# A change to a kernel

A Trainium2 kernel in Tile for eight cores. Each change is traced through the code before it is run; then its result is given, and at the end why.

## The inputs

From the reference program:

~~~python
kernel_name = 'mk_rec_standalone_d1_rec_r8_5ce131'
_drawn_inputs = setup_float32
def setup_float32(seed: int=0):
    np.random.seed(seed)
    _w = jnp.asarray
    def _rec_inputs():
        import jax
        import jax.numpy as jnp
        _rk = jax.random.key(0)
        r_inputs = -0.00171016 + 1.00035 * jax.random.normal(jax.random.fold_in(_rk, 1), (512, 40, 32), jnp.float32)
        return r_inputs
    r_inputs = _rec_inputs()
    def _L0_rec_setup():
        import jax, jax.numpy as jnp
        import numpy as np
        B, F0, K = (256, 40, 32)
        CIN_SIZE = [200, 200]
        def _cin(inputs, params):
            Bb, F0_, Kk = inputs.shape
            res = inputs
            outs = []
            for wq, wk, wv, cw in params:
                x0_wk = inputs * wk
                x0_wv = inputs * wv
                xi_wq = res * wq
                phi = jnp.einsum('bfk,bgk->bkfg', x0_wk, xi_wq)
                alpha = jax.nn.softmax(phi, axis=2)
                x = alpha * jnp.transpose(x0_wv, (0, 2, 1))[:, :, :, None]
                x = x.reshape(Bb, Kk, -1)
                out = jnp.einsum('bkc,cj->bjk', x, cw[0])
                outs.append(out)
                res = out
            cat = jnp.concatenate(outs, axis=1)
            return cat.sum(axis=-1)
        key = jax.random.key(0)
        ks = jax.random.split(key, 1 + 4 * len(CIN_SIZE))
        field_num = [F0] + CIN_SIZE
        d = {'inputs': jax.random.normal(ks[0], (B, F0, K), dtype=jnp.float32)}
        for i in range(len(CIN_SIZE)):
            d[f'wq{i}'] = jax.random.normal(ks[1 + 4 * i], (1, field_num[i], K), dtype=jnp.float32) * 0.05
            d[f'wk{i}'] = jax.random.normal(ks[2 + 4 * i], (1, F0, K), dtype=jnp.float32) * 0.05
            d[f'wv{i}'] = jax.random.normal(ks[3 + 4 * i], (1, F0, K), dtype=jnp.float32) * 0.05
            lim = (6.0 / (F0 * field_num[i] + field_num[i + 1])) ** 0.5
            d[f'cw{i}'] = jax.random.uniform(ks[4 + 4 * i], (1, F0 * field_num[i], field_num[i + 1]), minval=-lim, maxval=lim, dtype=jnp.float32)
        return d
    _L0_rec_all = _L0_rec_setup()
    _L0_rec_in = {k: v for k, v in _L0_rec_all.items() if k in ('wq0', 'wk0', 'wv0', 'cw0', 'wq1', 'wk1', 'wv1', 'cw1')}
    del _L0_rec_all
    return {'r_inputs': r_inputs, 'L0_rec_wq0': _L0_rec_in['wq0'], 'L0_rec_wk0': _L0_rec_in['wk0'], 'L0_rec_wv0': _L0_rec_in['wv0'], 'L0_rec_cw0': _L0_rec_in['cw0'], 'L0_rec_wq1': _L0_rec_in['wq1'], 'L0_rec_wk1': _L0_rec_in['wk1'], 'L0_rec_wv1': _L0_rec_in['wv1'], 'L0_rec_cw1': _L0_rec_in['cw1']}
def setup_float32(seed=0):
    import zlib
    import numpy as np
    out = dict(_drawn_inputs(seed))
    spreads = {}
    factors = {'L0_rec_wq0': 8.0, 'L0_rec_wk0': 8.0, 'L0_rec_wq1': 64.0, 'L0_rec_wk1': 64.0}
    for name, (base, spread) in spreads.items():
        noise = np.random.default_rng([zlib.crc32(name.encode()), seed]).standard_normal(out[name].shape)
        drawn = base * np.exp(spread * noise) if base else spread * noise
        out[name] = jnp.asarray(drawn.astype(out[name].dtype))
    for name, factor in factors.items():
        out[name] = (out[name] * factor).astype(out[name].dtype)
    return out
def setup_inputs():
    return {k: jnp.asarray(v).astype(jnp.bfloat16) for k, v in setup_float32(0).items()}
~~~

## The kernel

This version passes the check below. Parts that the changes do not touch are left out, as marked.

~~~python
import numpy as np
import concourse.bass as bass
import concourse.tile as tile
from concourse import mybir
BF = mybir.dt.bfloat16
F32 = mybir.dt.float32
AF = mybir.ActivationFunctionType
OP = mybir.AluOpType
AX = mybir.AxisListType
def input_shard_spec():
    return {"r_inputs": (("core_a", "core_b", "hbm"), None, None)}
def _consts():
    p = np.arange(128)
    kk = np.arange(16)
    c32 = np.arange(32)
    c16 = np.arange(16)
    cols = {}
    cols["I"] = np.eye(128)
    cols["mkk"] = np.repeat((p[:, None] % 16 == kk[None, :]), 10, axis=1)
    cols["mk16"] = (p[:, None] % 16 == kk[None, :])
    cols["m8"] = (np.arange(40)[None, :] % 8 == p[:, None] // 16)
    cols["SA"] = (p[:, None] % 32 == p[None, :] % 32)
    cols["SB"] = (p[:, None] % 8 == p[None, :] % 8)
    cols["SC"] = (p[:, None] % 8 == p[None, :] % 8) & (p[:, None] < 96)
    for u in range(2):
        cols[f"dK{u}"] = (c32[None, :] == u * 16 + p[:, None] % 16)
# ... lines 27 to 32 stand in the diff
        arrs.append(a.astype(np.float32))
        off += a.shape[1]
    tb = np.concatenate(arrs, axis=1)
    f = {}
    f["mfj"] = (p[:, None] // 32 == np.arange(4)[None, :])
    f["sgn"] = np.where((p[:, None] // 16) % 2 == 1, -1.0, 1.0)
    f["sC"] = (p[:, None] % 32 == c16[None, :])
    fn, fa, off = {}, [], 0
    for n, a in f.items():
        fn[n] = (off, a.shape[1])
        fa.append(a.astype(np.float32))
        off += a.shape[1]
    return names, tb, fn, np.concatenate(fa, axis=1)
def kernel(tc, ins, outs):
# ... lines 47 to 49 left out
    V, S, T, G = nc.vector, nc.scalar, nc.tensor, nc.gpsimd
    Q = nc.sync
    x = ins["r_inputs"]
    out = outs[0]
    cn, ctab, fn, ftab = _consts()
    ctab_d = nc.inline_tensor(ctab.astype(ml_dtypes.bfloat16), name="ctab")
    ftab_d = nc.inline_tensor(ftab, name="ftab")
    def v(t, off, *dims, p0=0, pn=None):
        base = t[:]
        ps, pc = base.ap[0]
        pn = pc - p0 if pn is None else pn
        return bass.AP(base.tensor, base.offset + p0 * ps + off, [[ps, pn]] + [list(q) for q in dims])
    def d(t, off, *dims):
        base = t[:]
        return bass.AP(base.tensor, base.offset + off, [list(q) for q in dims])
    with contextlib.ExitStack() as es:
        P = lambda name, bufs, **kw: es.enter_context(tc.tile_pool(name=name, bufs=bufs, **kw))
        cp = P("cp", 1)
        hp = P("hp", 2)
        qp = P("qp", 2)
        ep = P("ep", 1)
        dp = P("dp", 1, space=bass.MemoryType.DRAM)
        big = P("big", 3, space=bass.MemoryType.PSUM)
        pa = P("pa", 1, space=bass.MemoryType.PSUM)
        pb = P("pb", 1, space=bass.MemoryType.PSUM)
        def bankA():
# ... lines 76 to 81 stand in the diff
        S.preload_act_table_set("natural_log_exp_and_others")
        ct = cp.tile([128, ctab.shape[1]], BF, name="ct")
        ft = cp.tile([128, ftab.shape[1]], F32, name="ft")
# ... lines 85 to 90 stand in the diff
        def CB(n, *dims):
            a = C(n)
            return bass.AP(a.tensor, a.offset, [list(a.ap[0])] + [list(q) for q in dims])
        def F(n, j=0, w=1):
# ... lines 95 to 110 stand in the diff
        cw1b = cp.tile([80, 20, 200], BF, name="cw1b")
        vsel = [cp.tile([128, 8, 192], BF, name=f"vsel{i}") for i in range(2)]
        dB = cp.tile([128, 32 * 160], BF, name="dB")
        qn = cp.tile([128, 32, 40], BF, name="qn")
        qbb = cp.tile([128, 32, 4, 8], BF, name="qbb")
        mine = cp.tile([128, 400], BF, name="mine")
        C0 = (0, 3, 6, 7)
        cw0 = ins["L0_rec_cw0"]
        cw1 = ins["L0_rec_cw1"]
        G.memset(cw0b[96:128, :, :], 0.0)
# ... lines 121 to 126 left out
        Bd = dp.tile([8, 40, 200], BF, name="Bd")
        G.dma_start(out=d(Bd, 0, [200, 40], [8000, 8], [1, 200]), in_=d(cw0, 6400, [8000, 40], [200, 8], [1, 200]))
        for c in range(4):
            o, n = (0, 600) if c < 3 else (400, 200)
            G.dma_start(out=v(cw0b, o, [1, n], p0=32 * c, pn=32),
                        in_=d(Bd, C0[c] * 200 + o, [2000, 4], [8000, 8], [1, n]))
        Vd = dp.tile([4, 4, 40, 128], BF, name="Vd")
        Wd = dp.tile([4, 4, 4, 4, 384], BF, name="Wd")
        Qd = [dp.tile([8, 128, 200], BF, name=f"Qd{h}") for h in range(4)]
        Rd = [dp.tile([128, 200], BF, name=f"Rd{q}") for q in range(16)]
# ... lines 137 to 164 stand in the diff
            wqp = bankA()
            for gh in range(2):
                for kh in range(2):
                    T.matmul(wqp[:, kh * 200 + gh * 100:kh * 200 + gh * 100 + 100], lhsT=v(wqd, (gh * 2 + kh) * 128, [1, 128]),
                             rhs=C("I", 0, 100)[:, 0:100], start=True, stop=True)
            wq1r = cp.tile([128, 400], BF, name="wq1r")
            V.tensor_copy(wq1r[:], wqp[:, 0:400])
            wt["wq1r"] = wq1r
        st = {}
        def vload(h0, n):
            for h in range(h0, h0 + n):
                vn = hp.tile([80, 2, 16, 8], BF, name="vn")
                V.tensor_tensor(v(vn, 0, [128, 2], [1, 8], [8, 16]), v(xn, h * 256, [16, 2], [32, 8], [1, 16]),
                                v(wn, 64, [16, 2], [0, 8], [1, 16]), OP.mult)
                Q.dma_start(out=d(Vd, h * 20480, [128, 80], [10240, 2], [1, 128]), in_=vn[:])
            for c in range(4):
                Q.dma_start(out=d(Wd, c * 24576 + h0 * 1536, [384, n * 4], [6144, 4], [1, 384]),
                            in_=d(Vd, h0 * 20480 + C0[c] * 128, [5120, n * 4], [1280, 4], [1, 384]))
        def vread(h):
            vxa = hp.tile([128, 4, 10, 128], BF, name="vxa", bufs=1)
            for i in range(4):
                Q.dma_start(out=v(vxa, i * 1280, [1, 1280]), in_=d(Vd, h * 20480 + i * 5120, [1280, 4], [0, 32], [1, 1280]))
            vxb = hp.tile([128, 4, 384], BF, name="vxb", bufs=1)
# ... lines 188 to 196 stand in the diff
                    kh, b2 = divmod(i, 2)
                    T.matmul(xi[32 * i:32 * i + 32, g * 40:g * 40 + 40], lhsT=v(xd, (g * 2 + kh) * 128, [1, 32]),
                             rhs=C("I", 0, 80)[:, b2 * 40:b2 * 40 + 40], start=True, stop=True, skip_group_check=True)
            xr = hp.tile([128, 32, 40], BF, name="xr", bufs=4)
            q0 = hp.tile([128, 32, 40], BF, name="q0", bufs=1)
            a0s = hp.tile([128, 8, 40], BF, name="a0s", bufs=1)
            a1d = hp.tile([128, 8, 40, 2], BF, name="a1d", bufs=4)
            def amake(l):
                tmp = hp.tile([128, 8, 40], F32, name="atmp", bufs=1)
                V.tensor_tensor(tmp[:], v(xi, 0, [40, 8], [1, 40]), v(wks, l * 40, [0, 8], [1, 40]), OP.mult)
# ... lines 207 to 215 left out
            for u in range(2):
                L = big.tile([128, 2, 512], F32, name="big")
                for w in range(16):
                    g, i = divmod(u * 16 + w, 4)
                    kh, b2 = divmod(i, 2)
# ... lines 221 to 227 left out
            for i in range(4):
                for fj in range(4):
                    T.matmul(ab[32 * fj:32 * fj + 32, i * 80:i * 80 + 80], lhsT=C("I")[:, 32 * i:32 * i + 32],
                             rhs=v(a0s, fj * 10, [40, 8], [1, 10]), start=True, stop=True, skip_group_check=True)
            aB = hp.tile([128, 8, 4, 10], BF, name="aB", bufs=1)
            V.tensor_copy(v(aB, 0, [10, 4], [40, 8], [1, 10]), v(ab, 0, [80, 4], [10, 8], [1, 10]))
            st["xr", h], st["a1d", h] = xr, a1d
            st["e0", h] = (ep.tile([128, 4, 10, 128], BF, name="e0a", bufs=2), ep.tile([128, 4, 3, 128], BF, name="e0b", bufs=2))
            for hh in range(2):
                V.tensor_tensor(v(dB, hh * 2560, [160, 16], [10, 16], [1, 10]), v(aB, hh * 160, [10, 16], [0, 16], [1, 10]),
                                CB("mkk", [0, 16], [10, 16], [1, 10]), OP.mult)
                V.tensor_scalar(v(qn, hh * 640, [1, 640]), v(q0, hh * 640, [1, 640]), 0.0, None, OP.max)
# ... lines 240 to 248 stand in the diff
            if u < 4:
                i = u
                for j in range(2):
                    for w in range(2):
                        blk = (hh * 4 + j * 2 + w) * 4 + i
                        for fj in range(4):
                            T.matmul(v(L, j * 512 + w, [32, 10], [2, 16], p0=32 * fj, pn=32),
                                     lhsT=v(qn, blk * 40, [1, 32], p0=32 * fj, pn=32),
                                     rhs=v(dB, blk * 160, [1, 10], [10, 16], p0=32 * fj, pn=32),
                                     start=True, stop=True, skip_group_check=True)
                S.activation(v(e0a, i * 1280 + hh * 4, [2, 2], [8, 160], [1, 2]), v(L, 0, [512, 2], [2, 160], [1, 2]), AF.Exp)
            else:
                for i in range(4):
                    for g in range(4):
                        blk = (hh * 4 + g) * 4 + i
                        for c in range(4):
                            T.matmul(v(L, i * 256 + g, [64, 3], [4, 16], p0=32 * c, pn=32), lhsT=v(qbb, blk * 32, [1, 32]),
                                     rhs=v(dB, blk * 160 + C0[c], [1, 3], [10, 16]), start=True, stop=True, skip_group_check=True)
                S.activation(v(e0b, hh * 4, [384, 4], [8, 48], [1, 4]), v(L, 0, [256, 4], [4, 48], [1, 4]), AF.Exp)
# ... lines 268 to 331 stand in the diff
                T.matmul(pp[32 * h:32 * h + 16, 0:200], lhsT=C(f"sb{i % 2}"), rhs=o0[:, i, :], start=(i == 0), stop=(i == 3))
            V.tensor_copy(mine[32 * h:32 * h + 16, 0:200], pp[32 * h:32 * h + 16, 0:200])
        def l1pre(q):
            h, ql = divmod(q, 4)
            a1d, xr = st["a1d", h], st["xr", h]
            d1 = qp.tile([128, 2, 40, 16], BF, name="d1")
            V.tensor_tensor(v(d1, 0, [16, 80], [2, 8], [1, 2]), v(a1d, ql * 160, [2, 80], [0, 8], [1, 2]),
# ... lines 339 to 362 stand in the diff
            for f5 in range(5):
                for b2 in range(2):
                    for t in range(4):
                        T.matmul(sp[32 * t:32 * t + 32, 0:200], lhsT=C(f"dK{b2}"),
                                 rhs=v(e1, (t * 2 + b2) * 1000 + f5 * 200, [1, 200]),
                                 start=(f5 == 0 and b2 == 0), stop=(f5 == 4 and b2 == 1), skip_group_check=True)
            st["sp", q] = sp
        def l1r(q):
            sp = st["sp", q]
            S.activation(sp[:, 0:200], sp[:, 0:200], AF.Ln)
            r1 = qp.tile([128, 200], BF, name="r1")
            S.activation(r1[:], sp[:, 0:200], AF.Exp, scale=-1.0)
            Q.dma_start(out=d(Rd[q], 0, [200, 8], [1600, 16], [1, 200]), in_=r1[:])
            rr = qp.tile([128, 8, 200], BF, name="rr")
            Q.dma_start(out=v(rr, 0, [1, 1600]), in_=d(Rd[q], 0, [0, 8], [1600, 16], [1, 1600]))
            st["rr", q] = rr
        def l1norm(q):
            h, ql = divmod(q, 4)
            e1, rr, vs = st["e1", q], st["rr", q], vsel[q % 2]
            V.tensor_tensor(v(vs, 0, [192, 8], [40, 5], [1, 8]), v(st["xr", h], ql * 320, [40, 8], [8, 5], [1, 8]),
                            v(wt["wv1m"], 0, [40, 8], [8, 5], [1, 8]), OP.mult)
            for t in range(4):
                V.tensor_tensor(v(e1, t * 2000, [1000, 2], [200, 5], [1, 200]), v(e1, t * 2000, [1000, 2], [200, 5], [1, 200]),
                                v(rr, t * 400, [200, 2], [0, 5], [1, 200]), OP.mult)
        def l1k(q):
            h, ql = divmod(q, 4)
            e1, vs = st["e1", q], vsel[q % 2]
            kp = pa.tile([128, 512], F32, name="pa")
            for f5 in range(4):
                for kh in range(2):
                    for b in range(4):
                        blk = b // 2 * 4 + kh * 2 + b % 2
                        T.matmul(kp[32 * b:32 * b + 32, 0:200], lhsT=v(vs, blk * 192 + f5 * 32, [1, 32]),
                                 rhs=v(e1, blk * 1000 + f5 * 200, [1, 200]),
                                 start=(f5 == 0 and kh == 0), stop=(f5 == 3 and kh == 1), skip_group_check=True)
            for kh in range(2):
                for b in range(4):
                    blk = b // 2 * 4 + kh * 2 + b % 2
                    T.matmul(kp[32 * b:32 * b + 32, 200:400], lhsT=v(vs, blk * 192 + 160, [1, 32]),
                             rhs=v(e1, blk * 1000 + 800, [1, 200]),
                             start=(kh == 0), stop=(kh == 1), skip_group_check=True)
            xs = qp.tile([128, 2, 200], BF, name="xs")
# ... lines 405 to 416 stand in the diff
            seq = [[("a", c) for c in range(50) if c % 4 == i] + [("b", c) for c in range(20) if c % 4 == i] for i in range(4)]
            for n in range(max(len(s) for s in seq)):
                for i in range(4):
                    if n >= len(seq[i]):
                        continue
                    ty, c = seq[i][n]
                    if ty == "a":
                        lhsT, rhs = v(xa, c, [50, 16]), cw1a[:, c, :]
                    else:
# ... lines 426 to 526 stand in the diff
~~~

## The check

Each version is built for the chip and then run in the instruction-level simulator with its race detector on. The run must end, and the outputs must be finite and agree with the reference within bounds. A version can fail by a data race, a semaphore race, a deadlock, NaN or inf, wrong values, a read of memory that it has not written, or a refusal by the build. The simulator fills memory that was never written with NaN and refuses most reads of bytes that still belong to an earlier tile. Tile gives a tile its slot at its first write; tiles of one tag take their slots in the order in which the code first writes them, while other ready work may be reordered; a deadlock over slots is found when the kernel is built.

## Change 1, to the kernel above

~~~diff
--- before.py
+++ after.py
@@ -27,6 +27,10 @@
     for b2 in range(2):
         cols[f"sb{b2}"] = (c16[None, :] == (p[:, None] % 8) * 2 + b2)
     cols["Z"] = np.zeros((128, 32))
+    for g in range(8):
+        cols[f"Q{g}"] = (p[:, None] == c32[None, :] % 16 * 8 + g) * np.where(c32 >= 16, -1.0, 1.0)[None, :]
+    for b in range(4):
+        cols[f"R{b}"] = (p[:, None] % 64 // 16 == b) & (p[:, None] % 16 == p[None, :] % 16)
     names, arrs, off = {}, [], 0
     for n, a in cols.items():
         names[n] = (off, a.shape[1])
@@ -76,6 +80,8 @@
             return pa.tile([128, 512], F32, name="pa")
         def bankB():
             return pb.tile([128, 512], F32, name="pb")
+        def bankL2():
+            return big.tile([128, 2, 512], F32, name="big")
         def bankL():
             t = big.tile([128, 2, 512], F32, name="big")
             return t[:, 0, :]
@@ -85,6 +91,7 @@
         xn = cp.tile([80, 32, 32], BF, name="xn")
         wn = cp.tile([80, 5, 32], BF, name="wn")
         wqn = cp.tile([100, 2, 32], BF, name="wqn")
+        NC1 = cn["SA"][0]
         def C(n, p0=0, pn=128):
             o, w = cn[n]
             return ct[p0:p0 + pn, o:o + w]
@@ -95,16 +102,15 @@
             o, _ = fn[n]
             return ft[:, o + j:o + j + w]
         Q.dma_start(out=xn[:, 0:8, :], in_=d(x, 0, [32, 80], [2560, 8], [1, 32]))
-        S.dma_start(out=ct[:], in_=ctab_d[:])
-        Q.dma_start(out=wn[0:40, 0, :], in_=ins["L0_rec_wk0"][0, :, :])
-        S.dma_start(out=wn[0:40, 1, :], in_=ins["L0_rec_wq0"][0, :, :])
-        Q.dma_start(out=ft[:], in_=ftab_d[:])
-        S.dma_start(out=wn[0:40, 3, :], in_=ins["L0_rec_wk1"][0, :, :])
-        Q.dma_start(out=wn[0:40, 2, :], in_=ins["L0_rec_wv0"][0, :, :])
-        S.dma_start(out=wn[0:40, 4, :], in_=ins["L0_rec_wv1"][0, :, :])
+        S.dma_start(out=wn[0:40, 0, :], in_=ins["L0_rec_wk0"][0, :, :])
+        Q.dma_start(out=ct[:, 0:NC1], in_=ctab_d[:, 0:NC1])
+        S.dma_start(out=ft[:], in_=ftab_d[:])
+        Q.dma_start(out=wn[0:40, 1, :], in_=ins["L0_rec_wq0"][0, :, :])
+        S.dma_start(out=wn[0:40, 2, :], in_=ins["L0_rec_wv0"][0, :, :])
         Q.dma_start(out=wn[40:80, 2, :], in_=ins["L0_rec_wv0"][0, :, :])
         S.dma_start(out=wqn[:], in_=d(ins["L0_rec_wq1"], 0, [32, 100], [3200, 2], [1, 32]))
-        Q.dma_start(out=xn[:, 8:32, :], in_=d(x, 16 * 1280, [32, 80], [2560, 24], [1, 32]))
+        S.dma_start(out=wn[0:40, 3, :], in_=ins["L0_rec_wk1"][0, :, :])
+        S.dma_start(out=wn[0:40, 4, :], in_=ins["L0_rec_wv1"][0, :, :])
         cw0a = cp.tile([128, 10, 200], BF, name="cw0a")
         cw0b = cp.tile([128, 3, 200], BF, name="cw0b")
         cw1a = cp.tile([128, 50, 200], BF, name="cw1a")
@@ -137,28 +143,40 @@
         Xd = [dp.tile([16, 64, 200], BF, name=f"Xd{h}") for h in range(4)]
         wt = {}
         def weights0():
-            wd = hp.tile([40, 4, 2, 8, 16], BF, name="wd", tag="xd", bufs=1)
+            wd = hp.tile([40, 2, 2, 8, 16], BF, name="wd", bufs=1)
             V.tensor_copy(v(wd, 0, [128, 4], [16, 8], [1, 16]), v(wn, 0, [16, 4], [0, 8], [1, 16], pn=40))
-            V.tensor_copy(v(wd, 512, [128, 4], [16, 8], [1, 16]), v(wn, 96, [16, 4], [0, 8], [1, 16], pn=40))
             wis = bankA()
-            for wi, w in enumerate((0, 2)):
-                for i in range(4):
-                    kh, b2 = divmod(i, 2)
-                    T.matmul(wis[32 * i:32 * i + 32, wi * 40:wi * 40 + 40], lhsT=v(wd, (w * 2 + kh) * 128, [1, 32]),
-                             rhs=C("I", 0, 40)[:, 0:40], start=True, stop=True, skip_group_check=True)
+            for i in range(4):
+                kh, b2 = divmod(i, 2)
+                T.matmul(wis[32 * i:32 * i + 32, 0:40], lhsT=v(wd, kh * 128, [1, 32]),
+                         rhs=C("I", 0, 40)[:, 0:40], start=True, stop=True, skip_group_check=True)
             wks = cp.tile([128, 2, 40], F32, name="wks")
-            V.tensor_scalar(wks[:], v(wis, 0, [40, 2], [1, 40]), F("sgn"), None, OP.mult)
+            V.tensor_scalar(wks[:, 0, :], wis[:, 0:40], F("sgn"), None, OP.mult)
             wps = bankB()
-            for w in (1, 3):
-                for kh in range(2):
-                    T.matmul(wps[:, (w * 2 + kh) * 40:(w * 2 + kh) * 40 + 40], lhsT=v(wd, (w * 2 + kh) * 128, [1, 128]),
-                             rhs=C("I", 0, 40)[:, 0:40], start=True, stop=True)
+            for kh in range(2):
+                T.matmul(wps[:, kh * 40:kh * 40 + 40], lhsT=v(wd, (2 + kh) * 128, [1, 128]),
+                         rhs=C("I", 0, 40)[:, 0:40], start=True, stop=True)
             wq0s = cp.tile([128, 2, 2, 40], BF, name="wq0s")
-            V.tensor_scalar(wq0s[:], v(wps, 80, [40, 2], [0, 2], [1, 40]), F("sgn"), None, OP.mult)
+            V.tensor_scalar(wq0s[:], v(wps, 0, [40, 2], [0, 2], [1, 40]), F("sgn"), None, OP.mult)
+            wt.update(wks=wks, wq0s=wq0s)
+        def weights2():
+            wks = wt["wks"]
+            wd = hp.tile([40, 2, 2, 8, 16], BF, name="wd", bufs=1)
+            V.tensor_copy(v(wd, 0, [128, 4], [16, 8], [1, 16]), v(wn, 96, [16, 4], [0, 8], [1, 16], pn=40))
+            wis = bankA()
+            for i in range(4):
+                kh, b2 = divmod(i, 2)
+                T.matmul(wis[32 * i:32 * i + 32, 0:40], lhsT=v(wd, kh * 128, [1, 32]),
+                         rhs=C("I", 0, 40)[:, 0:40], start=True, stop=True, skip_group_check=True)
+            V.tensor_scalar(wks[:, 1, :], wis[:, 0:40], F("sgn"), None, OP.mult)
+            wps = bankB()
+            for kh in range(2):
+                T.matmul(wps[:, kh * 40:kh * 40 + 40], lhsT=v(wd, (2 + kh) * 128, [1, 128]),
+                         rhs=C("I", 0, 40)[:, 0:40], start=True, stop=True)
             wv1m = cp.tile([128, 2, 2, 2, 40], BF, name="wv1m")
             for g in range(2):
-                V.tensor_tensor(wv1m[:, g], v(wps, 240, [40, 2], [0, 2], [1, 40]), CB("m8", [0, 2], [0, 2], [1, 40]), OP.mult)
-            wt.update(wks=wks, wq0s=wq0s, wv1m=wv1m)
+                V.tensor_tensor(wv1m[:, g], v(wps, 0, [40, 2], [0, 2], [1, 40]), CB("m8", [0, 2], [0, 2], [1, 40]), OP.mult)
+            wt.update(wv1m=wv1m)
         def weights1():
             wqd = hp.tile([100, 2, 2, 16, 8], BF, name="wqd", tag="xd", bufs=1)
             V.tensor_copy(v(wqd, 0, [128, 4], [8, 16], [1, 8]), v(wqn, 0, [16, 4], [1, 16], [0, 8]))
@@ -188,9 +206,11 @@
             Q.dma_start(out=v(vxb, 0, [1, 1536]), in_=d(Wd, h * 1536, [6144, 16], [0, 8], [1, 1536]))
             st["vx", h] = vxa, vxb
         def prep(h, first=False, steady=False):
-            wks, wq0s = wt["wks"], wt["wq0s"]
             xd = hp.tile([80, 8, 2, 8, 16], BF, name="xd", tag="xd", bufs=1)
             V.tensor_copy(v(xd, 0, [128, 16], [16, 8], [1, 16]), v(xn, h * 256, [16, 16], [0, 8], [1, 16]))
+            if first:
+                yield
+            wks, wq0s = wt["wks"], wt["wq0s"]
             xi = bankB() if steady else bankA()
             for g in range(8):
                 for i in range(4):
@@ -240,9 +260,9 @@
                 for fj in range(4):
                     V.tensor_scalar(v(qbb, hh * 512 + fj * 8, [32, 16], [1, 8]), v(q0, hh * 640 + 32, [40, 16], [1, 8]),
                                     F("mfj", fj), 0.0, OP.mult, OP.max)
+            yield
             if first:
                 amake(1)
-            yield
         def l0unit(h, hh, u):
             e0a, e0b = st["e0", h]
             L = big.tile([128, 2, 512], F32, name="big")
@@ -268,64 +288,102 @@
         def l0rest(h, first=False):
             e0a, e0b = st["e0", h]
             vxa, vxb = st["vx", h]
-            wq1r = wt["wq1r"]
-            bk = bankL if first else bankB
             r0 = hp.tile([128, 2, 512], BF, name="r0", bufs=1)
-            for ty in range(2):
-                sp = bk() if ty else bankB()
-                nf = 10 if ty == 0 else 3
-                for f in range(nf):
-                    m = C("SA") if ty == 0 else C("SC" if f < 2 else "SB")
-                    src = v(e0a, f * 128, [1280, 4], [1, 128]) if ty == 0 else v(e0b, f * 128, [384, 4], [1, 128])
-                    T.matmul(v(sp, 0, [1, 512]), lhsT=m, rhs=src, start=(f == 0), stop=(f == nf - 1), skip_group_check=True)
-                    if f in (2, 5) and ty == 0:
-                        yield
-                yield
-                S.activation(v(sp, 0, [1, 512]), v(sp, 0, [1, 512]), AF.Ln)
-                S.activation(r0[:, ty, :], v(sp, 0, [1, 512]), AF.Exp, scale=-1.0)
             def norm(i):
                 V.tensor_tensor(e0a[:, i], e0a[:, i], v(r0, i * 128, [0, 10], [1, 128]), OP.mult)
                 V.tensor_tensor(e0a[:, i], e0a[:, i], vxa[:, i], OP.mult)
+            def normb():
+                V.tensor_tensor(e0b[:], e0b[:], v(r0, 512, [128, 4], [0, 3], [1, 128]), OP.mult)
+                V.tensor_tensor(e0b[:], e0b[:], v(vxb, 0, [384, 4], [1, 384]), OP.mult)
+            def inv(sp, o, n):
+                S.activation(v(sp, 0, [1, n]), v(sp, 0, [1, n]), AF.Ln)
+                S.activation(v(r0, o, [1, n]), v(sp, 0, [1, n]), AF.Exp, scale=-1.0)
+            def sumb(sp):
+                for f in range(3):
+                    T.matmul(v(sp, 0, [1, 512]), lhsT=C("SC" if f < 2 else "SB"), rhs=v(e0b, f * 128, [384, 4], [1, 128]),
+                             start=(f == 0), stop=(f == 2), skip_group_check=True)
             o0 = hp.tile([128, 4, 200], BF, name="o0", bufs=1)
             qs = hp.tile([128, 4, 2, 200], BF, name="qs", bufs=1)
             Os = {}
-            def contract(i, n0, n1):
-                i2, w = divmod(i, 2)
-                if n0 == 0 and w == 0:
-                    Os[i2] = bk() if i2 else bankB()
-                O = Os[i2]
-                for n in range(n0, n1):
+            def contract(n0, n1):
+                for nn in range(n0, n1):
+                    i, n = divmod(nn, 13)
+                    i2, w = divmod(i, 2)
+                    if n == 0 and w == 0:
+                        Os[i2] = bankL() if i2 and first else bankB()
+                    O = Os[i2]
                     l, r = (e0a[:, i, n, :], cw0a[:, n, :]) if n < 10 else (e0b[:, i, n - 10, :], cw0b[:, n - 10, :])
                     T.matmul(v(O, w * 200, [1, 200]), lhsT=l, rhs=r, start=(n == 0), stop=(n == 12), skip_group_check=True)
-                if n1 == 13 and w == 1:
-                    V.tensor_copy(o0[:, 2 * i2:2 * i2 + 2, :], v(O, 0, [200, 2], [1, 200]))
-                    qq = hp.tile([128, 2, 200], BF, name="qq", bufs=1)
-                    V.tensor_tensor(qq[:], o0[:, 2 * i2:2 * i2 + 2, :], v(wq1r, i2 * 200, [0, 2], [1, 200]), OP.mult)
-                    V.tensor_scalar(v(qs, i2 * 800, [400, 2], [1, 200]), qq[:], 0.0, None, OP.max)
-                    V.tensor_scalar(v(qs, i2 * 800 + 200, [400, 2], [1, 200]), qq[:], -1.0, 0.0, OP.mult, OP.max)
-                    Q.dma_start(out=d(Qd[h], i2 * 102400, [200, 128], [25600, 4], [1, 200]), in_=v(qs, i2 * 800, [200, 4], [1, 200]))
-                    Q.dma_start(out=v(st["q1", h], 0, [1, 1600], p0=64 * i2, pn=64), in_=d(Qd[h], i2 * 102400, [1600, 64], [1, 1600]))
-            st["q1", h] = hp.tile([128, 8, 200], BF, name="q1")
-            norm(0)
-            V.tensor_tensor(e0b[:], e0b[:], v(r0, 512, [128, 4], [0, 3], [1, 128]), OP.mult)
-            yield
-            V.tensor_tensor(e0b[:], e0b[:], v(vxb, 0, [384, 4], [1, 384]), OP.mult)
-            norm(1)
-            yield
-            norm(2)
-            contract(0, 0, 7)
-            yield
-            contract(0, 7, 13)
-            yield
-            norm(3)
-            contract(1, 0, 7)
-            yield
-            contract(1, 7, 13)
-            yield
-            for i in (2, 3):
-                contract(i, 0, 7)
-                yield
-                contract(i, 7, 13)
+                    if n == 12 and w == 1:
+                        V.tensor_copy(o0[:, 2 * i2:2 * i2 + 2, :], v(O, 0, [200, 2], [1, 200]))
+                        qq = hp.tile([128, 2, 200], BF, name="qq", bufs=2)
+                        V.tensor_tensor(qq[:], o0[:, 2 * i2:2 * i2 + 2, :], v(wq1r, i2 * 200, [0, 2], [1, 200]), OP.mult)
+                        if first:
+                            Os["q", i2] = qq
+                            continue
+                        V.tensor_scalar(v(qs, i2 * 800, [400, 2], [1, 200]), qq[:], 0.0, None, OP.max)
+                        V.tensor_scalar(v(qs, i2 * 800 + 200, [400, 2], [1, 200]), qq[:], -1.0, 0.0, OP.mult, OP.max)
+                        Q.dma_start(out=d(Qd[h], i2 * 102400, [200, 128], [25600, 4], [1, 200]), in_=v(qs, i2 * 800, [200, 4], [1, 200]))
+                        Q.dma_start(out=v(q1, 0, [1, 1600], p0=64 * i2, pn=64), in_=d(Qd[h], i2 * 102400, [1600, 64], [1, 1600]))
+            st["q1", h] = q1 = hp.tile([128, 8, 200], BF, name="q1")
+            if first:
+                us = [(h, hh, u) for u in range(5) for hh in range(2)]
+                for u in us[:4]:
+                    l0unit(*u)
+                for i in range(4):
+                    sp = (bankA, bankB)[i % 2]()
+                    for f in range(10):
+                        T.matmul(sp[:, 0:128], lhsT=C("SA"), rhs=e0a[:, i, f, :], start=(f == 0), stop=(f == 9))
+                    inv(sp, i * 128, 128)
+                    norm(i)
+                    if i < 3:
+                        for u in us[4 + 2 * i:6 + 2 * i]:
+                            l0unit(*u)
+                sp = bankA()
+                sumb(sp)
+                inv(sp, 512, 512)
+                normb()
+                weights1()
+                wq1r = wt["wq1r"]
+                contract(0, 52)
+                for gp in range(2):
+                    L = bankL2()
+                    for g4 in range(4):
+                        for i in range(4):
+                            T.matmul(L[32 * i:32 * i + 32, g4 // 2, g4 % 2 * 200:g4 % 2 * 200 + 200], lhsT=C(f"Q{gp * 4 + g4}"),
+                                     rhs=Os["q", i // 2][:, i % 2, :], start=True, stop=True, skip_group_check=True)
+                    S.activation(v(q1, gp * 800, [400, 2], [1, 400]), v(L, 0, [512, 2], [1, 400]), AF.Relu)
+                yield
+            else:
+                wq1r = wt["wq1r"]
+                sp = bankB()
+                for f in range(10):
+                    T.matmul(sp[:], lhsT=C("SA"), rhs=v(e0a, f * 128, [1280, 4], [1, 128]), start=(f == 0), stop=(f == 9))
+                    if f in (2, 5):
+                        yield
+                yield
+                inv(sp, 0, 512)
+                norm(0)
+                sp = bankB()
+                sumb(sp)
+                yield
+                inv(sp, 512, 512)
+                norm(1)
+                normb()
+                yield "idle"
+                norm(2)
+                contract(0, 9)
+                yield
+                contract(9, 18)
+                yield
+                norm(3)
+                contract(18, 26)
+                yield
+                contract(26, 35)
+                yield
+                contract(35, 44)
+                yield
+                contract(44, 52)
                 yield
             pp = bankB()
             for i in range(4):
@@ -339,24 +397,75 @@
                             CB("mk16", [0, 80], [2, 8], [1, 2]), OP.mult)
             st["d1", q] = d1
             st["e1", q] = ep.tile([128, 2, 4, 5, 200], BF, name="e1", bufs=3)
-        def l1pair(q, n):
+        def l1pair(q, n, gs=None):
             h, ql = divmod(q, 4)
             q1, d1, e1 = st["q1", h], st["d1", q], st["e1", q]
             def lmm(o, g, i, f5):
                 T.matmul(o, lhsT=v(d1, g * 640 + f5 * 128, [1, 128], p0=32 * i, pn=32),
                          rhs=v(q1, (ql * 2 + g) * 200, [1, 200], p0=32 * i, pn=32), start=True, stop=True, skip_group_check=True)
-            Ls = [big.tile([128, 2, 512], F32, name="big") for _ in range(2)]
-            for f in range(2):
+            Ls = [bankL2() for _ in range(2)]
+            for f in range(2 if gs is None else 1):
                 for i in range(4):
-                    g, f5 = (n // 2, n % 2 * 2 + f) if n < 4 else (f, 4)
+                    g, f5 = (n // 2, n % 2 * 2 + f) if n < 4 else (f if gs is None else gs, 4)
                     lmm(Ls[i // 2][:, i % 2, f * 200:f * 200 + 200], g, i, f5)
             for j in range(2):
                 if n < 4:
                     S.activation(v(e1, n // 2 * 4000 + j * 2000 + n % 2 * 400, [1000, 2], [1, 400]),
                                  v(Ls[j], 0, [512, 2], [1, 400]), AF.Exp)
-                else:
+                elif gs is None:
                     S.activation(v(e1, j * 2000 + 800, [1000, 2], [4000, 2], [1, 200]),
                                  v(Ls[j], 0, [512, 2], [200, 2], [1, 200]), AF.Exp)
+                else:
+                    S.activation(v(e1, gs * 4000 + j * 2000 + 800, [1000, 2], [1, 200]),
+                                 v(Ls[j], 0, [512, 2], [1, 200]), AF.Exp)
+        def tailS(g):
+            e1 = st["e1", 15]
+            sp = (bankA, bankB)[g]()
+            for f5 in range(5):
+                for b2 in range(2):
+                    for t in (2 * g, 2 * g + 1):
+                        T.matmul(sp[32 * t:32 * t + 32, 0:200], lhsT=C(f"dK{b2}"),
+                                 rhs=v(e1, (t * 2 + b2) * 1000 + f5 * 200, [1, 200]),
+                                 start=(f5 == 0 and b2 == 0), stop=(f5 == 4 and b2 == 1), skip_group_check=True)
+            st["tsp", g] = sp
+        def tailR(g):
+            sp = st["tsp", g]
+            S.activation(sp[64 * g:64 * g + 64, 0:200], sp[64 * g:64 * g + 64, 0:200], AF.Ln)
+            if g == 0:
+                st["tr1"] = qp.tile([128, 200], BF, name="r1")
+                st["trr"] = qp.tile([128, 8, 200], BF, name="rr")
+            r1, rr = st["tr1"], st["trr"]
+            S.activation(r1[64 * g:64 * g + 64, :], sp[64 * g:64 * g + 64, 0:200], AF.Exp, scale=-1.0)
+            L = bankL2()
+            for b in range(4):
+                T.matmul(L[:, b // 2, b % 2 * 200:b % 2 * 200 + 200], lhsT=C(f"R{b}", 64 * g, 64), rhs=r1[64 * g:64 * g + 64, :],
+                         start=True, stop=True, skip_group_check=True)
+            S.copy(v(rr, g * 800, [400, 2], [1, 400]), v(L, 0, [512, 2], [1, 400]))
+        def tailN(g):
+            e1, rr = st["e1", 15], st["trr"]
+            for t in (2 * g, 2 * g + 1):
+                V.tensor_tensor(v(e1, t * 2000, [1000, 2], [200, 5], [1, 200]), v(e1, t * 2000, [1000, 2], [200, 5], [1, 200]),
+                                v(rr, t * 400, [200, 2], [0, 5], [1, 200]), OP.mult)
+        def tailK(g):
+            e1, vs = st["e1", 15], vsel[1]
+            xa, xb = st["xa"]
+            kp = (bankA, bankB)[g]()
+            for part in range(2):
+                fr = range(4) if part == 0 else (4,)
+                for kh in range(2):
+                    for f5 in fr:
+                        for b in (2 * g, 2 * g + 1):
+                            blk = b // 2 * 4 + kh * 2 + b % 2
+                            T.matmul(kp[32 * b:32 * b + 32, part * 200:part * 200 + 200],
+                                     lhsT=v(vs, blk * 192 + (160 if part else f5 * 32), [1, 32]),
+                                     rhs=v(e1, blk * 1000 + f5 * 200, [1, 200]),
+                                     start=(f5 == fr[0] and kh == 0), stop=(f5 == fr[-1] and kh == 1), skip_group_check=True)
+            xs = qp.tile([128, 2, 200], BF, name="xs")
+            V.tensor_copy(xs[64 * g:64 * g + 64], kp[64 * g:64 * g + 64, 0:400].rearrange("p (a b) -> p a b", a=2))
+            for b in (2 * g, 2 * g + 1):
+                eng = (Q, S)[b % 2]
+                eng.dma_start(out=v(xa, (12 + b) * 50, [1, 50]), in_=v(xs, 0, [50, 4], [1, 50], p0=32 * b, pn=32))
+                eng.dma_start(out=v(xb, (12 + b) * 20, [1, 20]), in_=v(xs, 200, [20, 10], [1, 20], p0=32 * b, pn=8))
         def l1S(q):
             e1 = st["e1", q]
             sp = pa.tile([128, 512], F32, name="pa")
@@ -405,12 +514,19 @@
             V.tensor_copy(xs[:], kp[:, 0:400].rearrange("p (a b) -> p a b", a=2))
             for a in range(2):
                 Q.dma_start(out=d(Xd[h], ql * 4 * 12800 + a * 6400, [12800, 4], [1, 6400]), in_=xs[:, a, :])
-        def fin(h):
+        def finload(h, nb):
             xa = hp.tile([128, 16, 50], BF, name="xa", bufs=1)
             xb = hp.tile([80, 16, 20], BF, name="xb", bufs=1)
-            Q.dma_start(out=v(xa, 0, [50, 16], [1, 50]), in_=d(Xd[h], 0, [50, 128], [12800, 16], [1, 50]))
-            Q.dma_start(out=v(xb, 0, [20, 16], [1, 20]), in_=d(Xd[h], 6400, [20, 80], [12800, 16], [1, 20]))
-            yield
+            Q.dma_start(out=v(xa, 0, [50, nb], [1, 50]), in_=d(Xd[h], 0, [50, 128], [12800, nb], [1, 50]))
+            Q.dma_start(out=v(xb, 0, [20, nb], [1, 20]), in_=d(Xd[h], 6400, [20, 80], [12800, nb], [1, 20]))
+            st["xa"] = xa, xb
+        def fin(h):
+            if h < 3:
+                finload(h, 16)
+                yield "idle"
+                yield "idle"
+                yield "idle"
+            xa, xb = st["xa"]
             fp = bankB()
             for i in range(4):
                 T.matmul(fp[32 * i:32 * i + 32, 0:200], lhsT=C("Z"), rhs=cw1a[:, 0, :], start=True, stop=False, skip_group_check=True)
@@ -426,101 +542,143 @@
                         lhsT, rhs = v(xb, c, [20, 16]), cw1b[:, c, :]
                     T.matmul(fp[32 * i:32 * i + 16, 0:200], lhsT=lhsT, rhs=rhs, start=False, stop=(n == len(seq[i]) - 1),
                              skip_group_check=True)
-                if n % 6 == 5:
+                if n in (8,):
                     yield
             yield
             fs = hp.tile([128, 200], F32, name="fs", bufs=1)
             V.tensor_copy(fs[:], fp[:, 0:200])
             f2 = bankB()
-            T.matmul(f2[32 * h:32 * h + 16, 0:200], lhsT=F("sC", 0, 16), rhs=fs[:], start=True, stop=True)
-            V.tensor_copy(mine[32 * h:32 * h + 16, 200:400], f2[32 * h:32 * h + 16, 0:200])
+            o = 32 * h if h < 3 else 0
+            T.matmul(f2[o:o + 16, 0:200], lhsT=F("sC", 0, 16), rhs=fs[:], start=True, stop=True)
+            if h < 3:
+                V.tensor_copy(mine[o:o + 16, 200:400], f2[o:o + 16, 0:200])
+            else:
+                V.tensor_copy(mine2[:], f2[0:16, 0:200])
         B = []
+        LU = {(0, 2): 1, (4, 4): 2, (8, 4): 3}
+        def warm(n=3):
+            t = bankB()
+            for _ in range(n):
+                T.matmul(t[:, 0:400], lhsT=C("I"), rhs=cw1a[:, 0:2, :], start=True, stop=True)
         def bstep():
             while B:
                 try:
-                    next(B[0])
+                    if next(B[0]) == "idle":
+                        warm()
                     return
                 except StopIteration:
                     B.pop(0)
+            warm()
         def run(g):
             for _ in g:
                 pass
         def units(h):
             return [(h, hh, u) for hh in range(2) for u in range(5)]
+        g0 = prep(0, True)
+        next(g0)
         weights0()
         vload(0, 1)
         vread(0)
-        run(prep(0, True))
-        for u in units(0):
-            l0unit(*u)
-        weights1()
-        run(l0rest(0, True))
+        Q.dma_start(out=ct[:, NC1:], in_=ctab_d[:, NC1:])
+        Q.dma_start(out=xn[:, 8:32, :], in_=d(x, 16 * 1280, [32, 80], [2560, 24], [1, 32]))
+        next(g0)
+        next(g0)
+        r0g = l0rest(0, True)
+        next(r0g)
+        weights2()
+        run(g0)
+        run(r0g)
+        l1pre(0)
         run(prep(1))
-        for u in units(1):
-            l0unit(*u)
         vload(1, 3)
-        vread(1)
-        r1g = l0rest(1)
-        for _ in range(6):
-            next(r1g)
-        def late(h):
-            vread(h)
+        def after(h, g, load=False):
+            if load:
+                vread(h)
             while ("u", h) not in st:
-                yield
-            yield from l0rest(h)
-        def after(h, g):
-            while ("u", h) not in st:
-                yield
+                yield "idle"
             yield from g
         def loadw():
             for n in range(5):
                 G.dma_start(out=v(cw1a, n * 2000, [1, 2000]), in_=d(cw1, n * 2000, [10000, 128], [1, 2000]))
                 yield
             G.dma_start(out=v(cw1b, 0, [1, 4000]), in_=d(cw1, 32 * 40000, [4000, 80], [1, 4000]))
-        B.extend([prep(2, steady=True), r1g, after(2, prep(3, steady=True)), late(2), late(3), fin(0), fin(1)])
         lw = loadw()
+        next(lw)
+        def rest(h):
+            yield from l0rest(h)
+        mine2 = cp.tile([16, 200], BF, name="mine2")
+        for h in range(1, 4):
+            B.append(after(h, rest(h), True))
+            if h < 3:
+                B.append(prep(h + 1, steady=True))
+        B.extend([fin(0), fin(1)])
+        us = []
         with tc.manual_schedule(engines={mybir.EngineType.PE, mybir.EngineType.Activation}):
-            us = []
             for q in range(16):
-                l1pre(q)
-                if 3 <= q < 9:
+                if q:
+                    l1pre(q)
+                if 1 <= q < 7:
                     next(lw, None)
                 for s in range(5):
-                    l1pair(q, s)
+                    if q < 15:
+                        l1pair(q, s)
+                    elif s == 2:
+                        l1pair(q, 4, 0)
+                    else:
+                        l1pair(q, (0, 1, 0, 2, 3)[s])
                     if s == 0 and q > 0:
                         l1S(q - 1)
                         if q > 1:
                             l1norm(q - 2)
                     elif s == 3 and q > 1:
                         l1k(q - 2)
-                    else:
+                    elif q < 15:
                         bstep()
+                        if q in (1, 2, 3, 5, 6, 7):
+                            bstep()
                     if s == 1 and q > 0:
                         l1r(q - 1)
+                    if q == 15 and s == 3:
+                        tailS(0)
                     if us:
                         for _ in range(2):
-                            st["u", us[0][0]] = len(us) == 1 or st.pop(("u", us[0][0]), 0)
-                            if len(us) > 1:
-                                st.pop(("u", us[0][0]))
+                            hu = us[0][0]
                             l0unit(*us.pop(0))
+                            if not us:
+                                st["u", hu] = True
                         bstep()
-                    if (q, s) in ((1, 0), (3, 4)):
-                        us = units(2 + q // 2)
-            l1S(15)
+                    if (q, s) in LU:
+                        us = units(LU[q, s])
+                    if (q, s) == (13, 4):
+                        B.append(fin(2))
             l1norm(14)
-            l1r(15)
+            l1pair(15, 4, 1)
+            tailR(0)
             l1k(14)
-            l1norm(15)
             while B:
                 bstep()
-            run(fin(2))
-            l1k(15)
+            finload(3, 12)
+            tailS(1)
+            V.tensor_tensor(v(vsel[1], 0, [192, 8], [40, 5], [1, 8]), v(st["xr", 3], 3 * 320, [40, 8], [8, 5], [1, 8]),
+                            v(wt["wv1m"], 0, [40, 8], [8, 5], [1, 8]), OP.mult)
+            tailN(0)
+            tailR(1)
+            tailN(1)
+            tailK(0)
+            tailK(1)
             run(fin(3))
+        every2 = hp.tile([16, 8, 200], BF, name="every2", tag="qs", bufs=1)
         every = hp.tile([128, 8, 400], BF, name="every", tag="vxa", bufs=1)
         with tc.collective(replica_groups=[list(range(8))], shared_outs=[every[:]], sems=1) as cc:
             (recv,) = cc.sems
             cc.remote_dma_broadcast_einops(every[:], mine[:], remote_sem=recv, repeat="R p f -> S p R f")
             cc.wait_inc(recv, 16, acquire=[every[:]])
+        with tc.collective(replica_groups=[list(range(8))], shared_outs=[every2[:]], sems=1) as cc:
+            (recv,) = cc.sems
+            cc.remote_dma_broadcast_einops(every2[:], mine2[:], remote_sem=recv, repeat="R p f -> S p R f")
+            cc.wait_inc(recv, 16, acquire=[every2[:]])
         for h in range(4):
-            nc.sync.dma_start(out=d(out, h * 16 * 400, [400, 16], [64 * 400, 8], [1, 400]),
-                              in_=v(every, 0, [400, 8], [1, 400], p0=32 * h, pn=16))
+            n = 400 if h < 3 else 200
+            Q.dma_start(out=d(out, h * 16 * 400, [400, 16], [64 * 400, 8], [1, n]),
+                        in_=v(every, 0, [400, 8], [1, n], p0=32 * h, pn=16))
+        Q.dma_start(out=d(out, 48 * 400 + 200, [400, 16], [64 * 400, 8], [1, 200]), in_=every2[:])
~~~

### Trace

1. Hunks in order.
 - Tables: `Q0..7` (32 columns each) and `R0..3` (128 each) added; `ct` grows from 856 to 1624 columns.
 - `bankL2`, `NC1`; loads reordered; `ct` loaded in two parts.
 - `weights0` split into `weights0` (wk0, wq0) and `weights2` (wk1, wv1); `wd` gets its own tag; both take `bankA` and `bankB`.
 - `prep`: new first yield; the last yield moves ahead of `amake(1)`.
 - `l0rest`: first-path with interleaved units, `bankA`/`bankB` sums and an on-chip `q1`; steady path re-chunked.
 - `l1pair` gains `gs`; `tailS/R/N/K` added for q=15.
 - `fin` split with `finload`; `mine2`, `every2`, a second collective; a new driver with `warm`.

2. Table split. `NC1` is the offset of `SA`: 128+160+16+40 = 344, so part one holds I, mkk, mk16, m8. Before the second `ct` DMA only `weights0` reads it in printed lines, through `C("I", 0, 40)`. `xn[:, 0:8, :]` is 256 elements and `prep(0)` reads 16×16 = 256. Both are written first by `Q.dma_start(out=ct[:, 0:NC1]` and `out=xn[:, 0:8, :]`.

3. Space, in bytes per partition rounded to 32. Constants with wt tiles and `mine2` come to 63360. `hp` is 57824, with `wd` 1024 and `qq` 1600. `qp` is 13952. `ep` is 20480+6144+48000 = 74624. The sum is 209760. The Trainium skill's SBUF page gives about 208 KiB usable, so about 3,000 remain over the printed tiles. Tiles in unprinted lines are not counted.

4. First-path `q1`. `Q{g}` gives row 32i+c the value ±qq_i[(c%16)*8+g]. The old route through `Qd` put p at partition 64*i2+32w+16s+p//8, block p%8. With i = 2*i2+w these agree, and Relu of the negated copy equals max(-qq, 0). Sums: `sp` for i=0 needs unit u=0, within `us[:4]`; i=2 needs u=2, issued after i=0; i=3 needs u=3, issued after i=1; `sumb` needs u=4, issued after i=2. Values hold.

5. Tail. `R{b}` gives rr[m, (4g+b)*200] = r1[64g+16b+m%16], as the old `Rd` round trip did. At q=15 the order (0, 1, 4/gs 0, 2, 3) completes e1's g=0 half before `tailS(0)`. `tailK` finishes part 0 in each quadrant before part 1's start flag clears the bits, so no partial sum is lost. The DMA into `xa` walks r, then four runs of 50: index 4r+k = p, matching the old read. `xb` uses 8 rows of 10 runs = 80.

6. `prep(0, True)` is now suspended across other code. `xi = bankB() if steady else bankA()` with steady False puts `xi` in `pa`, which has one buffer. `amake(l)` reads it: `v(xi, 0, [40, 8], [1, 40]), v(wks, l * 40, ...)`. The first `next(g0)` stops after `xd`. Two more advance it; how many yields stand in the left-out lines is not visible. For `l0unit` to find `st["e0", 0]` at `next(r0g)`, the generator must be past that assignment, and it must still be alive for the driver to get through, so it stands at the final yield, before `if first: amake(1)`. The printed `run(g0)` then issues `amake(1)`.

7. Can `pa` be taken between those points? `next(r0g)` runs `sp = (bankA, bankB)[i % 2]()` for i=0 and 2, then `sp = bankA()` for `sumb`, then `weights1` takes `bankA`. `weights2()` then takes `wis = bankA()`. All are first written, in code order, after `xi` and before `amake(1)` is issued. Each needs the only slot, which stays with `xi` until its last reader, `amake(1)`, is done.

8. Could `amake(1)` run early, since other ready work may be reordered? It reads `wks[:, 1, :]`. That half is written only by `V.tensor_scalar(wks[:, 1, :], wis[:, 0:40], ...)` in `weights2`, from `wis`. So `amake(1)` waits for `wis`; `wis` waits for `pa` behind the `sp` tiles; the first `sp` waits for `xi`; `xi` waits for `amake(1)`. The cycle closes even with `wis` alone. In the old order `weights0` wrote both halves of `wks` before `prep` began, and `amake(1)` was issued before the next `bankA`, so no such loop existed. An escape would need `xi` rebound to a copy in the left-out lines 207 to 215 or 221 to 227; no printed line does that.

9. Steady path, briefly. `warm` takes `pb` only at "idle" yields or with `B` empty; at those points the open generator holds no unfinished `pb` tile: in `l0rest` the second `sp` is already read by `inv`, and in `fin` the idles precede `fp`. `tailS(0)` holds `pa` until `tailR(0)`, with no `l1k` between. `rest(1)`'s q1 DMAs fall in its 11th step, at q=2, before `l1pair(4)`.

10. Output. `mine[96:112, 200:400]` is no longer written by `fin(3)`, but the final DMA takes only 200 columns for h=3 and the rest from `every2`. Whether left-out lines initialise `mine`, which is broadcast whole, is not shown.

11. Weighing. The initialisation of `mine` and the uncounted bytes rest on unseen lines. The slot cycle `xi` → `amake(1)` → `wks[:, 1]` → `wis` → `pa` rests on printed lines and holds on every schedule. The forecast is a deadlock over the `pa` slot, found when the kernel is built.

Verdict before the run: it deadlocks (chance of passing: 12 in 100).

### Result

The version deadlocked.

~~~text
concourse.bass_interp.DeadlockException: Deadlock detected!
Tile xd_809 (needed by I-810, InstTensorCopy from kernel.py::210) is waiting for a slot of tag 'xd' (without tag= or offset=, a tile's tag is its name) of pool 'hp' (bufs=1); all of that tag's slots are held by wqd_676.
Tile pa_404 (needed by I-405, InstMatmult from kernel.py::336) is waiting for a slot of tag 'pa' (without tag= or offset=, a tile's tag is its name) of pool 'pa' (bufs=1); all of that tag's slots are held by pa_215.
Tile vxa_958 (needed by I-959, InstDMACopy from kernel.py::204) is waiting for a slot of tag 'vxa' (without tag= or offset=, a tile's tag is its name) of pool 'hp' (bufs=1); all of that tag's slots are held by vxa_206.
Tile vxb_963 (needed by I-964, InstDMACopy from kernel.py::206) is waiting for a slot of tag 'vxb' (without tag= or offset=, a tile's tag is its name) of pool 'hp' (bufs=1); all of that tag's slots are held by vxb_211.
If the tiles on a line above must be live at the same time, raise bufs= for their tag or give some of them another tag.
Core 0, ins I-406, InstMatmult from kernel.py::336 deadlocked waiting for instruction I-405, InstMatmult from kernel.py::336 to start in instruction I-406
Core 0, ins I-407, InstMatmult from kernel.py::336 deadlocked waiting for instruction I-406, InstMatmult from kernel.py::336 to start in instruction I-407
Core 0, ins I-415, InstActivation from kernel.py::299 deadlocked waiting for instruction I-414, InstMatmult from kernels/tile_ow
~~~

## Trying a fix

Step 8 found this fault. In the message, `pa_404` is the first `sp` of `l0rest(0, True)` and `pa_215` is `xi`, held for `amake(1)`. `xd_809`, `vxa_958` and `vxb_963` are work queued behind that cycle.

~~~diff
--- before.py
+++ after.py
@@ -261,4 +261,8 @@
                     V.tensor_scalar(v(qbb, hh * 512 + fj * 8, [32, 16], [1, 8]), v(q0, hh * 640 + 32, [40, 16], [1, 8]),
                                     F("mfj", fj), 0.0, OP.mult, OP.max)
+            if first:
+                xis = hp.tile([128, 320], F32, name="xis", tag="q0", bufs=1)
+                V.tensor_copy(xis[:], xi[:, 0:320])
+                xi = xis
             yield
             if first:
~~~

The exact F32 copy frees `pa` before `l0rest`, so `weights2` can supply `wks[:, 1, :]` while `amake(1)` reads SBUF. The copy takes 1280 of the 2560 bytes of the `q0` slot, whose printed readers come earlier and whose next printed tile is in `prep(1)`, so no space is added. A second fault could still hide in the steady path or the tail, and the initialisation of `mine` is not printed. Passing is more likely than not. Chance of passing: 72 in 100.

The patched version read memory that it had not written, or went out of bounds.

~~~text
concourse.bass_interp.WorkerFailure: Worker process crashed during simulation: 1 (exit code 1), 2 (exit code 1), 3 (exit code 1), 4 (exit code 1), 5 (exit code 1), 6 (exit code 1), 7 (exit code 1), 8 (exit code 1)
Worker 1 raised RuntimeError: Attempt to read data for sbuf tensor q1_3877 (id: 156) accessed memory that's potentially conflicting with
- q1_1433 (line 332, id: 76)
(The other workers' errors are in this exception's `raised`, and on stderr.)
~~~

### A second try, on top of the first

The deadlock is gone; a fault it hid now shows. `q1_3877` likely is the tile of `rest(3)`, in the slot of `q1_1433` from `rest(1)` (`q1` has two buffers). `LU` starts `units(3)` after (8, 4), so `("u", 3)` is set at (9, 4), where the `bstep()` of `if us:` runs step 1 of `l0rest(3)`. At three calls per q, q=10 runs steps 2 to 4 and q=11 steps 5 to 7. The DMAs into `q1` come in step 8, `contract(18, 26)`, and step 11, `contract(44, 52)`, yet `l1pair(12, 0)` reads both halves first. The change's tuple `(1, 2, 3, 5, 6, 7)` doubles calls for h=1 and h=2 only; their step 11 falls at (2, 4) and (7, 2), in time. Four more steps are needed; doubling only q=10 or only q=11 gives three.

~~~diff
--- before.py
+++ after.py
@@ -639,5 +639,5 @@
                     elif q < 15:
                         bstep()
-                        if q in (1, 2, 3, 5, 6, 7):
+                        if q in (1, 2, 3, 5, 6, 7, 10, 11):
                             bstep()
                     if s == 1 and q > 0:
~~~

With six calls each, q=10 runs steps 2 to 7 and q=11 runs steps 8 to 11 by s=2, so both halves of `q1` are written before `l1pair(12, 0)`. No tile is added. `fin(0)` and `fin(1)` start earlier, but their last inputs come from `l1k(3)` at q=5 and `l1k(7)` at q=9, and `fin(2)` is still appended after `l1k(11)`. The tail and the second collective have not been exercised and remain the risk. Chance of passing: 77 in 100.

The patched version passed the check.

The run confirms both patches together; neither was run alone in a passing version, and the patched version was not run on a chip. They cure the faults and keep `weights2` after the first part of `l0rest(0, True)`. The price is one copy of `xi`, which borrows the `q0` slot until `amake(1)` has read it, and six more `bstep()` calls over q=10 and q=11. An earlier `LU` entry for `units(3)` would need `prep(3)` to have set `st["e0", 3]` by then, and how many yields stand in the left-out lines of `prep` is not visible.

## Why change 1 failed

The slot rule stated with the check decides the first fault: tiles of one tag are first written in code order, and `pa = P("pa", 1, ...)` gives them one slot. A reader of the tile in that slot may therefore not need a value that a later `pa` tile produces.

The second fault has its own rule: a read waits only for writes that the code has already issued. A read that stands ahead of its tile's first write gets no wait, and in a slot that an earlier tile has used it meets bytes that still belong to that tile, most reads of which the check refuses. The old driver was protected by its distance: it picked up `units(3)` after (3, 4), not (8, 4).

On a chip. The build stops while the instructions are being ordered, so no program exists and nothing reaches a chip.

The trace in hindsight. Steps 6 to 8 decided the deadlock and hold; their doubt about the left-out lines (the yields, a copy of `xi`) is closed by the build's message. The trace missed the second fault: step 9 timed `rest(1)` against `l1pair(4)` but never `rest(3)` against `l1pair(12)`.

One detail of step 9 is false: "q1 DMAs fall in its 11th step". Only the pair for i2=1 does; the pair for i2=0 is issued in the 8th, `contract(18, 26)`. Both fall at q=2, so its conclusion for h=1 stands.

The uncounted bytes and the unseen initialisation of `mine` from step 11 are unchanged in the patched version, so the check accepts both.

To carry over. When a generator is suspended between a PSUM tile's write and its last reader, and the code resumed meanwhile takes the same one-buffer pool, check whether that last reader needs a value which only a later tile of the pool can produce. When generator steps are spread over a loop, count them against the first reader for every h, not only for the first.
